# A change to a kernel

A Trainium2 kernel in Tile. Each change is traced through the code before it is run; then its result is given, and at the end why.

## The inputs

From the reference program:

~~~python
kernel_name = 'mk_conv_preact_d2_conv_nhwc96_8543c6'
~~~

The reference program's inputs, by name, type and shape:

~~~text
x: float32 [16, 64, 64, 96]
L0_conv_W1: float32 [384, 96]
L0_conv_b1: float32 [384]
L0_conv_W2: float32 [96, 384]
L0_conv_b2: float32 [96]
L0_conv_coef: float32 [384, 3]
L1_conv_in_proj_w: float32 [384, 96]
L1_conv_conv_w: float32 [192, 1, 3, 3]
L1_conv_conv_b: float32 [192]
L1_conv_x_proj_weight: float32 [4, 38, 192]
L1_conv_dt_projs_weight: float32 [4, 192, 6]
L1_conv_dt_projs_bias: float32 [4, 192]
L1_conv_A_logs: float32 [768, 16]
L1_conv_Ds: float32 [768]
L1_conv_out_norm_w: float32 [192]
L1_conv_out_norm_b: float32 [192]
L1_conv_out_proj_w: float32 [96, 192]
~~~

## The kernel

This version passes the check below. Parts that the changes do not touch are left out, as marked.

~~~python
from contextlib import ExitStack
import numpy as np
import concourse.bass as bass
import concourse.tile as tile
from concourse import mybir
from concourse._compat import with_exitstack
F32 = mybir.dt.float32
AF = mybir.ActivationFunctionType
ALU = mybir.AluOpType
AX = mybir.AxisListType
PSUM = bass.MemoryType.PSUM
C = 96
HW = 64
L = HW * HW
UPS = 2 * HW
HB = 3
DI = 2 * C
NS = 16
ND = 4
RANK = 6
T = 1024
NT = L // T
NQ = 4
QT = T // NQ
TB = 512
GEPS = 1e-5
NEPS = 1e-5
BOTH = "natural_log_exp_and_others"
POS = 3 * 8 * 6 * NQ
SLICES = 476
PSLICES = 60
@with_exitstack
def tile_two_blocks(
    ctx: ExitStack, tc: tile.TileContext,
    x, w1, w1t, b1, w2t, b2, coef, inpt, convw, convb, xpt, dtw, alog, dsk, onw, onb, opt,
    up, down, fold, ident, gmask, pmat, bumps, out,
):
    nc = tc.nc
    B = x.shape[0]
    const = ctx.enter_context(tc.tile_pool(name="const", bufs=1))
    dram = ctx.enter_context(tc.tile_pool(name="dram", bufs=2, space=bass.MemoryType.DRAM))
    dimg = ctx.enter_context(tc.tile_pool(name="dimg", bufs=3, space=bass.MemoryType.DRAM))
    def load(src, name):
        t = const.tile(list(src.shape), F32, name=name)
        nc.sync.dma_start(out=t, in_=src)
        return t
    w1t_s = load(w1t, "w1t_s")
    b1_s = load(b1, "b1_s")
    up_s = load(up, "up_s")
    down_s = load(down, "down_s")
# ... lines 51 to 58 left out
    pmat_s = load(pmat, "pmat_s")
    zwt_s = const.tile([C, DI], F32, name="zwt_s")
    nc.sync.dma_start(out=zwt_s, in_=inpt[:, DI:2 * DI])
    one_s = const.tile([128, 1], F32, name="one_s")
    nc.gpsimd.memset(one_s, 1.0)
    eps_g = const.tile([128, 1], F32, name="eps_g")
    nc.gpsimd.memset(eps_g, GEPS)
    eps_n = const.tile([128, 1], F32, name="eps_n")
    nc.gpsimd.memset(eps_n, NEPS)
    mean_s = const.tile([128, C], F32, name="mean_s")
    nc.gpsimd.memset(mean_s, 1.0 / DI)
    w2c_s = const.tile([128, HB, C], F32, name="w2c_s")
    mt_s = const.tile([C, C], F32, name="mt_s")
    cb_s = const.tile([C, 1], F32, name="cb_s")
    wtap_s = const.tile([C, 9, DI], F32, name="wtap_s")
    pd_s = const.tile([128, 2, DI], F32, name="pd_s")
    ow_s = const.tile([128, 2, C], F32, name="ow_s")
    ob_s = const.tile([128, 2, C], F32, name="ob_s")
    with tc.tile_pool(name="setup", bufs=1) as sp, tc.tile_pool(name="setup_ps", bufs=1, space=PSUM) as spp:
        w1_r = sp.tile([128, HB, C], F32, name="w1_r")
        nc.sync.dma_start(out=w1_r, in_=w1)
        w2_r = sp.tile([128, HB, C], F32, name="w2_r")
        nc.sync.dma_start(out=w2_r, in_=w2t)
        cf = sp.tile([128, HB, 3], F32, name="cf")
        nc.sync.dma_start(out=cf, in_=coef)
        b2_r = sp.tile([C, 1], F32, name="b2_r")
        nc.sync.dma_start(out=b2_r, in_=b2)
        w2c1 = sp.tile([128, HB, C], F32, name="w2c1")
        cv = sp.tile([128, HB], F32, name="cv")
# ... lines 88 to 93 left out
        m_ps = spp.tile([C, C], F32, name="m_ps")
# ... lines 95 to 97 left out
        cb_ps = spp.tile([C, 1], F32, name="cb_ps")
# ... lines 99 to 101 left out
        inx = sp.tile([C, DI], F32, name="inx")
        nc.sync.dma_start(out=inx, in_=inpt[:, 0:DI])
        cw = sp.tile([C, 9, DI], F32, name="cw")
# ... lines 105 to 109 left out
        dsk_r = sp.tile([128, 2, ND], F32, name="dsk_r")
        nc.sync.dma_start(out=dsk_r, in_=dsk)
        dsum = sp.tile([128, 2], F32, name="dsum")
        nc.vector.tensor_reduce(dsum, dsk_r, AX.X, ALU.add)
        nc.vector.memset(dsum[0:64, 1:2], 1.0)
        on_r = sp.tile([128, 2, 2], F32, name="on_r")
        nc.sync.dma_start(out=on_r[:, :, 0], in_=onw)
        nc.sync.dma_start(out=on_r[:, :, 1], in_=onb)
        op_r = sp.tile([128, 2, C], F32, name="op_r")
# ... lines 119 to 123 left out
    b16 = ctx.enter_context(tc.tile_pool(name="b16", bufs=1))
    b18 = ctx.enter_context(tc.tile_pool(name="b18", bufs=1))
    b12 = ctx.enter_context(tc.tile_pool(name="b12", bufs=1))
    b2p = ctx.enter_context(tc.tile_pool(name="b2", bufs=11))
    small = ctx.enter_context(tc.tile_pool(name="small", bufs=1))
    lin = const.tile([C, C], F32, name="lin")
    banks = []
    def bank(shape, name):
        return banks[-1].tile(shape, F32, name=name, tag="bank")
    def piece(shape, name):
        return b2p.tile(shape, F32, name=name, tag="piece")
    def norm(xt):
        s = small.tile([C, 8], F32, name="gs")
# ... lines 137 to 145 left out
        junk8 = small.tile([C, 8], F32, name="junk8")
        nmean = small.tile([C, 1], F32, name="nmean")
        nc.scalar.activation(junk8, m_ps, AF.Identity, scale=-1.0, accum_out=nmean)
        s2 = small.tile([C, 8], F32, name="gs2")
# ... lines 150 to 160 left out
        var = small.tile([C, 1], F32, name="var")
        nc.scalar.activation(junk8, v_ps, AF.Identity, accum_out=var)
        rg = small.tile([C, 1], F32, name="rg")
        nc.scalar.activation(var, var, AF.Ln, bias=eps_g[0:C])
        nc.scalar.activation(rg, var, AF.Exp, scale=-0.5)
        nb = small.tile([C, 1], F32, name="nb")
        yield
        nc.vector.tensor_mul(nb, nmean, rg)
        yield
        return rg, nb
    def front(mi):
        x_c = x[mi].rearrange("h c w -> c h w")
        x_h = x[mi]
        made = image[mi] = {
            "xs": dimg.tile([3, 128, L], F32, name="xs_d"),
            "z": dimg.tile([DI, L], F32, name="z_d"),
            "x1": dimg.tile([C, L], F32, name="x1_d"),
        }
        xt = b16.tile([C, L], F32, name="xt", tag="b16")
        nc.scalar.dma_start(out=xt.rearrange("c (h w) -> c h w", w=HW), in_=x_c)
        for _ in range(4):
            yield
        rg, nb = yield from norm(xt)
        nc.scalar.activation(lin, mt_s, AF.Identity, scale=rg)
        k_ps = bank([C, 1], "k_ps")
        nc.tensor.matmul(k_ps, lhsT=mt_s, rhs=nb, start=True, stop=True)
        yield
        shift = small.tile([C, 1], F32, name="shift")
        nc.vector.tensor_add(shift, k_ps, cb_s)
        nc.vector.tensor_add(lin, lin, ident_s[0:C, 0:C])
        yield
        s_d = dram.tile([UPS, C, HW], F32, name="s_d")
        def fetch_x(cg):
            xr = []
            for i in range(2):
                t = piece([128, 8, HW], "xr")
                for a in range(2):
                    c0 = 48 * a + 16 * cg + 8 * i
                    nc.sync.dma_start(out=t[64 * a:64 * a + 64], in_=x_h[:, c0:c0 + 8, :])
                xr.append(t)
            return xr
        for p0 in range(0, UPS, 32):
            t1 = b18.tile([HW, 32, C], F32, name="t1", tag="b18")
            t2 = b12.tile([UPS, 32, C], F32, name="t2", tag="b12")
            xr = fetch_x(0)
            for _ in range(3):
                yield
            for cg in range(3):
                u_ps = [bank([HW, 16, 32], "u_ps") for _ in range(2)]
                for k in range(16):
                    for a in range(2):
                        on = slice(64 * a, 64 * a + 64)
                        nc.tensor.matmul(
                            u_ps[a][:, k, :], lhsT=xr[k // 8][on, k % 8, :], rhs=up_s[on, p0:p0 + 32],
                            start=True, stop=True,
                        )
                    if k == 7:
                        yield
                if cg < 2:
                    xr = fetch_x(cg + 1)
                yield
                for a in range(2):
                    c0 = 48 * a + 16 * cg
                    nc.scalar.copy(t1[:, :, c0:c0 + 16].rearrange("w p c -> w c p"), u_ps[a])
                    yield
            def widen(g):
                ps = bank([C, 4, UPS], "xu_ps")
                for p in range(4):
                    nc.tensor.matmul(
                        ps[:, p, :], lhsT=t1[:, 4 * g + p, :], rhs=up_s[0:HW, :], start=True, stop=True
                    )
                return ps
            def normed(ps):
                xu = piece([C, 4, UPS], "xu")
                nc.scalar.activation(xu, ps, AF.Identity, scale=rg, bias=nb)
                return xu
            xu_ps = widen(0)
            yield
            xu = normed(xu_ps)
            yield
            o_last = None
            for g in range(8):
                h_ps, hsq = [None] * HB, [None] * HB
                for j in range(HB + 1):
                    if j:
                        hsq[j - 1] = piece([128, 4 * UPS], "hsq")
                        nc.scalar.activation(hsq[j - 1], h_ps[j - 1], AF.Square, bias=b1_s[:, j - 1:j])
                    elif o_last is not None:
                        nc.scalar.copy(*o_last)
                    if j < HB:
                        h_ps[j] = bank([128, 4 * UPS], "h_ps")
                        nc.tensor.matmul(
                            h_ps[j], lhsT=w1t_s[:, 128 * j:128 * (j + 1)],
                            rhs=xu.rearrange("c p q -> c (p q)"), start=True, stop=True,
                        )
                    elif g < 7:
                        xu_ps = widen(g + 1)
                    yield
                o_ps = bank([UPS, 4, C], "o_ps")
                for p in range(4):
                    if p == 2:
                        yield
                    for j in range(HB):
                        nc.tensor.matmul(
                            o_ps[:, p, :], lhsT=hsq[j][:, UPS * p:UPS * (p + 1)], rhs=w2c_s[:, j, :],
                            start=(j == 0), stop=(j == HB - 1),
                        )
                    if p == 1 and g < 7:
                        xu_next = normed(xu_ps)
                row = 4 * g
                o_last = t2[:, row:row + 4, :], o_ps
                if g < 7:
                    xu = xu_next
                yield
            nc.scalar.copy(*o_last)
            yield
            d_ps, sd = {}, {}
            for cg in range(3 + 2):
                if cg < 3:
                    d_ps[cg] = bank([128, 8, HW], "d_ps")
                    for k in range(8):
                        for e in range(4):
                            nc.tensor.matmul(
                                d_ps[cg][32 * e:32 * e + 32, k, :], lhsT=t2[:, :, 32 * cg + 8 * e + k], rhs=down_s,
                                start=True, stop=True,
                            )
                if cg - 2 in sd:
                    for e in range(4):
                        c0 = 32 * (cg - 2) + 8 * e
                        nc.sync.dma_start(out=s_d[p0:p0 + 32, c0:c0 + 8, :], in_=sd[cg - 2][32 * e:32 * e + 32])
                if cg - 1 in d_ps:
                    sd[cg - 1] = piece([128, 8, HW], "sd")
                    nc.scalar.copy(sd[cg - 1], d_ps.pop(cg - 1))
                yield
        s = [
            b12.tile([UPS, C, 32], F32, name="s0", tag="b12"), b18.tile([UPS, C, 32], F32, name="s1", tag="b18")
        ]
        for _ in range(2):
            yield
        for i in range(2):
            nc.scalar.dma_start(out=s[i], in_=s_d[:, :, 32 * i:32 * i + 32])
        for _ in range(8):
            yield
        x1 = xt
        x1v = x1.rearrange("c (h w) -> c w h", w=HW)
        done = None
        for j0 in range(0, HW + 8, 8):
            if done is not None:
                nc.scalar.activation(x1v[:, j0 - 8:j0, :], done, AF.Identity, bias=shift)
            if j0 < HW:
                done = bank([C, 8, HW], "e_ps")
                nc.tensor.matmul(
                    done, lhsT=lin, rhs=x1v[:, j0:j0 + 8, :], start=True, stop=False, skip_group_check=True
                )
                for j in range(8):
                    nc.tensor.matmul(
                        done[:, j, :], lhsT=s[j0 // 32][:, :, (j0 + j) % 32], rhs=down_s, start=False, stop=True,
                        skip_group_check=True,
                    )
            yield
        nc.scalar.dma_start(out=made["x1"], in_=x1)
        rg, nb = yield from norm(x1)
        xgp = b18.tile([C, HW + 2, HW + 2], F32, name="xgp", tag="b18")
        for edge in (xgp[:, 0, :], xgp[:, HW + 1, :], xgp[:, 1:HW + 1, 0], xgp[:, 1:HW + 1, HW + 1]):
            nc.vector.memset(edge, 0.0)
        for t in range(8):
            nc.scalar.activation(
                xgp[:, 8 * t + 1:8 * t + 9, 1:HW + 1],
                x1[:, TB * t:TB * t + TB].rearrange("c (h w) -> c h w", w=HW), AF.Identity, scale=rg, bias=nb,
            )
            yield
        for i, n, tiles, both in ((0, 128, 8, 0), (1, 64, 4, 4)):
            col = b16.tile([128, tiles * TB], F32, name="col", tag="b16")
            parts = [(n * k, t0) for k, t0 in enumerate((0, both)[:128 // n])]
            turned = None
            def turn(t, row, z):
                nc.scalar.copy(
                    col.rearrange("c (w h) -> c h w", w=HW)[:, 8 * t:8 * t + 8, :],
                    row.rearrange("c (h w) -> c h w", w=HW),
                )
                for p, t0 in parts:
                    cols = slice(TB * (t + t0), TB * (t + t0) + TB)
                    nc.sync.dma_start(out=made["xs"][2 * i, 0:n, cols], in_=row[p:p + n])
                    nc.sync.dma_start(out=made["z"][128 * i:128 * i + n, cols], in_=z[p:p + n])
            for t in range(tiles):
                c_ps = bank([128, 8, HW], "c_ps")
                for tap in range(9):
                    dy, dx = divmod(tap, 3)
                    for p, t0 in parts:
                        h0 = 8 * (t + t0) + dy
                        nc.tensor.matmul(
                            c_ps[p:p + n], lhsT=wtap_s[:, tap, 128 * i:128 * i + n],
                            rhs=xgp[:, h0:h0 + 8, dx:dx + HW], start=(tap == 0), stop=(tap == 8),
                            skip_group_check=True,
                        )
                    if tap == 2 and turned is not None:
                        turn(*turned)
                    if tap % 3 == 2 and tap < 8:
                        yield
                z_ps = bank([128, 8, HW], "z_ps")
                for p, t0 in parts:
                    h0 = 8 * (t + t0) + 1
                    nc.tensor.matmul(
                        z_ps[p:p + n], lhsT=zwt_s[:, 128 * i:128 * i + n], rhs=xgp[:, h0:h0 + 8, 1:HW + 1],
                        start=True, stop=True, skip_group_check=True,
                    )
                yield
                row, z = piece([128, TB], "row"), piece([128, TB], "z")
                nc.scalar.activation(row, c_ps.rearrange("c h w -> c (h w)"), AF.Silu, bias=convb_s[:, i:i + 1])
                nc.scalar.activation(z, z_ps.rearrange("c h w -> c (h w)"), AF.Silu)
                nc.scalar.preload_act_table_set(BOTH)
                turned = t, row, z
                yield
            turn(*turned)
            yield
            if i == 0:
                nc.scalar.dma_start(out=made["xs"][1], in_=col)
            else:
                for p, t0 in parts:
                    to = made["xs"][2, 64:128, :].rearrange("c (w h) -> c w h", h=HW)
                    nc.scalar.dma_start(
                        out=to[:, :, 8 * t0:8 * t0 + 32], in_=col[p:p + n].rearrange("c (w h) -> c w h", w=HW)
                    )
    def finish(mi):
        y_d, xs_d, z_d, x1_d = (image[mi][k] for k in ("y", "xs", "z", "x1"))
        ycol = [b18.tile([128, L], F32, name="ycol0", tag="b18"), b16.tile([64, L], F32, name="ycol1", tag="b16")]
        nc.scalar.dma_start(out=ycol[0], in_=y_d[1, 0:128, :])
        nc.scalar.dma_start(out=ycol[1], in_=y_d[1, 128:DI, :])
        def fetch_y(t):
            cols = slice(TB * t, TB * t + TB)
            y0, u0, yu = piece([128, TB], "y0"), piece([128, TB], "u0"), piece([128, TB], "yu")
            nc.sync.dma_start(out=y0, in_=y_d[0, 0:128, cols])
            nc.sync.dma_start(out=u0, in_=xs_d[0, :, cols])
            nc.sync.dma_start(out=yu[0:64], in_=y_d[0, 128:DI, cols])
            nc.sync.dma_start(out=yu[64:128], in_=xs_d[2, 0:64, cols])
            return y0, u0, yu
        ahead = fetch_y(0)
        for _ in range(6):
            yield
        tail = None
        for t in range(8):
            cols = slice(TB * t, TB * t + TB)
            y0, u0, yu = ahead
            yc, sq, yz = [], [], []
            for ob, n in ((0, 128), (1, 64)):
                oc = slice(128 * ob, 128 * ob + n)
                y_ps = bank([n, 8, HW], "yc")
                for i, (w, of) in enumerate(((pmat_s[:, 0, oc], y0), (pd_s[:, 0, oc], u0), (pd_s[:, 1, oc], yu))):
                    nc.tensor.matmul(
                        y_ps, lhsT=w, rhs=of.rearrange("c (h w) -> c h w", w=HW), start=(i == 0), stop=False
                    )
                if tail is not None:
                    tail = next(tail, None) and tail
                if ob == 1:
                    sq.append(piece([128, TB], "sq"))
                    nc.scalar.activation(sq[0], yc[0], AF.Square)
                yield
                for i in range(2):
                    nc.tensor.matmul(
                        y_ps, lhsT=pmat_s[0:128 if i == 0 else 64, i, oc],
                        rhs=ycol[i].rearrange("c (w h) -> c h w", h=HW)[:, 8 * t:8 * t + 8, :],
                        start=False, stop=(i == 1),
                    )
                if tail is not None:
                    tail = next(tail, None) and tail
                if ob == 0:
                    z0, z1, xt = piece([128, TB], "z0"), piece([64, TB], "z1"), piece([C, TB], "xt")
                    nc.sync.dma_start(out=z0, in_=z_d[0:128, cols])
                    nc.sync.dma_start(out=z1, in_=z_d[128:DI, cols])
                    nc.sync.dma_start(out=xt, in_=x1_d[:, cols])
                else:
                    yz.append(piece([128, TB], "yz"))
                    nc.vector.tensor_mul(yz[0], yc[0], z0)
                yc.append(y_ps.rearrange("c h w -> c (h w)"))
                yield
            v_ps = bank([C, TB], "v_ps")
            sq.append(piece([64, TB], "sq"))
            nc.scalar.activation(sq[1], yc[1], AF.Square)
            nc.tensor.matmul(v_ps, lhsT=mean_s, rhs=sq[0], start=True, stop=False)
            yield
            yz.append(piece([64, TB], "yz"))
            nc.vector.tensor_mul(yz[1], yc[1], z1)
            nc.tensor.matmul(v_ps, lhsT=mean_s[0:64], rhs=sq[1], start=False, stop=True)
            if t < 7:
                ahead = fetch_y(t + 1)
            yield
            r = piece([C, TB], "r")
            nc.scalar.activation(r, v_ps, AF.Ln, bias=eps_n[0:C])
            nc.scalar.activation(r, r, AF.Exp, scale=-0.5)
            o_ps = bank([C, TB], "o_ps")
            for i, n in ((0, 128), (1, 64)):
                nc.tensor.matmul(o_ps, lhsT=ow_s[0:n, i, :], rhs=yz[i], start=(i == 0), stop=(i == 1))
            yield
            e_ps = bank([C, TB], "oe_ps")
            for i, (w, of) in enumerate(((ob_s[:, 0, :], z0), (ob_s[0:64, 1, :], z1), (ident_s[0:C, 0:C], xt))):
                nc.tensor.matmul(e_ps, lhsT=w, rhs=of, start=(i == 0), stop=False)
            nc.vector.tensor_mul(r, o_ps, r)
            yield
            def end(r, e_ps, cols):
                nc.tensor.matmul(e_ps, lhsT=ident_s[0:C, 0:C], rhs=r, start=False, stop=True)
                yield True
                o = piece([C, TB], "o")
                nc.scalar.copy(o, e_ps)
                yield True
                nc.sync.dma_start(out=out[mi, :, cols], in_=o)
            tail = end(r, e_ps, cols)
        for _ in tail:
            yield
# ... lines 469 to 472 left out
    def scan():
        with ExitStack() as es:
            pj = es.enter_context(tc.tile_pool(name="sc_pj", bufs=1))
            up_ = es.enter_context(tc.tile_pool(name="sc_u", bufs=3))
            cp = es.enter_context(tc.tile_pool(name="sc_bc", bufs=5))
            p3 = es.enter_context(tc.tile_pool(name="sc_3", bufs=3))
            p4 = es.enter_context(tc.tile_pool(name="sc_4", bufs=4))
            p2 = es.enter_context(tc.tile_pool(name="sc_2", bufs=2))
            yp = es.enter_context(tc.tile_pool(name="sc_y", bufs=1))
            stp = es.enter_context(tc.tile_pool(name="sc_st", bufs=2))
            banks.append(es.enter_context(tc.tile_pool(name="b_ps", bufs=2, space=PSUM)))
            aps = es.enter_context(tc.tile_pool(name="sc_aps", bufs=2, space=PSUM))
            yps = es.enter_context(tc.tile_pool(name="sc_yps", bufs=1, space=PSUM))
            gps = es.enter_context(tc.tile_pool(name="sc_gps", bufs=1, space=PSUM))
            def project(mi, pair, lc, out):
                out["rows"] = rows = dram.tile([2, 2 * NS, T], F32, name="rows")
                out["delta"] = [dram.tile([128, T], F32, name=f"delta_d{v}") for v in range(3)]
                out["dtu"] = [dram.tile([128, T], F32, name=f"dtu_d{v}") for v in range(3)]
                xs_d = image[mi]["xs"]
                for t in range(0, T, TB):
                    u = []
                    for v in range(3):
                        uv = up_.tile([128, TB], F32, name="u")
# ... lines 496 to 499 left out
                    pp = gps.tile([128, TB], F32, name="pp", tag="g")
# ... lines 501 to 503 left out
                    pr = pj.tile([128, TB], F32, name="pr")
                    nc.scalar.activation(pr, pp, AF.Identity, bias=bumps_s)
                    for i, v in enumerate((0, 2, 1)):
                        if i == 0:
                            yield
                        s = gps.tile([128, TB], F32, name="s", tag="g")
# ... lines 510 to 516 left out
                        e = pj.tile([128, TB], F32, name="e")
                        d = pj.tile([128, TB], F32, name="d")
# ... lines 519 to 530 left out
                        dtu = pj.tile([128, TB], F32, name="dtu")
                        delta = pj.tile([128, TB], F32, name="delta")
# ... lines 533 to 538 left out
            def fetch(what, ctx, bi, e):
                v, s0, r = blocks[bi]
                t = (p4 if what == "dtu" else p3).tile([128, T], F32, name=what)
                nc.sync.dma_start(
                    out=t,
                    in_=ctx[what][v][32 * (s0 + e):32 * (s0 + e) + 32, :].unsqueeze(1).to_broadcast([32, NQ, T]),
                )
                return t
            def fetch_bc(ctx, r, j):
                got = []
                for what in range(2):
                    t = cp.tile([128, T], F32, name="bt" if what == 0 else "ct")
                    first = NS * what + NQ * j
                    nc.sync.dma_start(
                        out=t, in_=ctx["rows"][r, first:first + NQ, :].unsqueeze(0).to_broadcast([32, NQ, T])
                    )
                    got.append(t)
                return got
            ypart = {}
            def fetch_y0(lc, bi):
                y0 = yp.tile([128, 2 * QT], F32, name="y0")
                nc.sync.dma_start(out=y0, in_=ypart[lc, bi])
                return y0
# ... lines 562 to 570 left out
            def group(n, e):
                st, bi, _ = units[n]
                v, s0, r = blocks[bi]
                return 2 * steps[st][1] + r, s0 + e if v < 2 else 4 + e
            das, bs, hcs = {}, {}, {}
            def decay(n, e):
                k, g = group(n, e)
                da = aps.tile([128, T], F32, name="da")
                nc.scalar.activation(da, ops["delta", n // NQ, e], AF.Exp, scale=a_s[:, k, g, units[n][2]:units[n][2] + 1])
                das[n, e] = da
            def drive(n, e):
                b = p3.tile([128, T], F32, name="b")
                nc.gpsimd.tensor_mul(b, ops["dtu", n // NQ, e], bc[blocks[units[n][1]][2], units[n][2]][0])
                bs[n, e] = b
            def recur(n, e, out):
                st, bi, j = units[n]
                pair = steps[st][1]
                da, b = das.pop((n, e)), bs.pop((n, e))
                before = 0.0 if st % NT == 0 else states[bi][0][:, e, j:j + 1]
                if pair == 0:
                    nc.vector.tensor_tensor_scan(out, da, b, before, ALU.mult, ALU.add)
                else:
                    nc.vector.tensor_tensor_scan(out[:, ::-1], da[:, ::-1], b[:, ::-1], before, ALU.mult, ALU.add)
            def keep(n, e, h, copy):
                st, bi, j = units[n]
                if st % NT < NT - 1:
                    end = h[:, T - 1:T] if steps[st][1] == 0 else h[:, 0:1]
                    copy(states[bi][1][:, e, j:j + 1], end)
            def read_out(n):
                st, bi, j = units[n]
                _, pair, lc = steps[st]
                if j == 0:
                    ys[n // NQ] = yps.tile([128, 2, QT], F32, name="y")
# ... lines 604 to 616 left out
            def store(n):
                st, bi, _ = units[n]
                mi, pair, lc = steps[st]
                v, s0, r = blocks[bi]
                yt = yp.tile([128, 2, QT], F32, name="yt")
                nc.scalar.copy(yt, ys.pop(n // NQ))
                yield
                if pair == 0:
                    part = dram.tile([128, 2 * QT], F32, name="part", tag=f"part{lc}_{bi}")
                    ypart[lc, bi] = part
                    nc.sync.dma_start(out=part, in_=yt.rearrange("p e t -> p (e t)"))
                else:
                    g = s0 if v < 2 else 4
                    for q in range(NQ):
                        first = T * lc + QT * q
# ... lines 632 to 637 left out
            class Background:
                def __init__(self, gen, slices, positions):
                    self.gen, self.slices, self.positions, self.at, self.n = gen, slices, positions, 0, 0
                def slot(self):
                    self.at += 1
                    if self.gen is not None and self.n * self.positions < self.at * self.slices:
                        self.n += 1
                        if next(self.gen, 0) == 0:
                            self.gen = None
                def drain(self):
                    while self.gen is not None:
                        self.n += 1
                        if next(self.gen, 0) == 0:
                            self.gen = None
            nothing = Background(None, 0, 1)
            ahead_gen = behind_gen = step_gen = nothing
            def slot():
                step_gen.slot()
                (ahead_gen if ahead_gen.gen is not None else behind_gen).slot()
            for e in range(2):
                drive(0, e)
                decay(0, e)
            last = len(units) - 1
            storing = None
            for n, (st, bi, j) in enumerate(units):
                mi, pair, lc = steps[st]
                v, s0, r = blocks[bi]
                m = n // NQ
                if n % per_image == 0:
                    image[mi]["y"] = dram.tile([2, DI, L], F32, name="y_d")
                    behind_gen.drain()
                    ahead_gen = behind_gen = nothing
                    if mi + 1 < B:
                        ahead_gen = Background(front(mi + 1), SLICES, POS)
                elif n % per_image == 2 and mi > 0:
                    behind_gen = Background(finish(mi - 1), SLICES, POS)
                if j == 0:
                    if bi == 0 and st + 1 < len(steps):
                        if steps[st + 1][0] > mi:
                            ahead_gen.drain()
                        step_gen = Background(project(*steps[st + 1], ctxs[st + 1]), PSLICES, 62)
                    new = stp.tile([128, 2, NQ], F32, name="new", tag=f"st{bi}")
# ... lines 680 to 700 left out
                hc = p2.tile([128, T], F32, name="hc")
# ... lines 702 to 711 left out
                h = p2.tile([128, T], F32, name="h")
                recur(n, 1, h)
                keep(n, 1, h, nc.vector.tensor_copy)
                if n < last:
                    decay(n + 1, 1)
                if n and units[n - 1][2] == NQ - 1:
                    storing = store(n - 1)
                    next(storing)
                nc.gpsimd.tensor_mul(h, h, bc[r, j][1])
                hcs[n, 1] = h
                slot()
                if storing is not None:
                    next(storing, 0)
                    storing = None
                if bi == 2:
                    bc[1, j] = fetch_bc(ctxs[st], 1, j)
                elif bi == len(blocks) - 1 and st + 1 < len(steps):
                    bc[0, j] = fetch_bc(ctxs[st + 1], 0, j)
            read_out(last)
            for _ in store(last):
                pass
            behind_gen.drain()
            banks.pop()
    with tc.manual_schedule():
        with tc.tile_pool(name="first_ps", bufs=8, space=PSUM) as pool:
            banks.append(pool)
            for _ in front(0):
                pass
            banks.pop()
        scan()
        with tc.tile_pool(name="last_ps", bufs=8, space=PSUM) as pool:
            banks.append(pool)
            for _ in finish(B - 1):
                pass
            banks.pop()
def _low_pass(n, edge):
    r = np.zeros(n)
    lo = n // 4
    r[:lo] = 1.0
    r[n - lo + 1:] = 1.0
    r[lo] = r[n - lo] = edge
    k = np.arange(n)
    return (np.cos(2 * np.pi * (np.outer(k, k) % n) / n) @ r) / n
def _constants():
    p, j = np.arange(UPS)[:, None], np.arange(HW)[None, :]
    up = 2.0 * _low_pass(UPS, 1.0)[(p - 2 * j) % UPS]
    down = _low_pass(UPS, 0.5)[(2 * j - p) % UPS]
    c = np.arange(C)
    p128, c32 = np.arange(128), np.arange(32)
    bumps = np.zeros((128, 1))
    bumps[[2 * NS + RANK, 64 + 2 * NS + RANK]] = 1.0
    made = {
        "up": np.concatenate([up.T, up.T]),
        "down": down,
        "fold": p128[:, None] // NQ == c32[None, :],
        "ident": np.eye(128),
        "gmask": (c[:, None] // 3 == c[None, :] // 3) / (3.0 * L),
        "pmat": _blocks(np.eye(DI) - 1.0 / DI),
        "bumps": bumps,
    }
    return {k: np.ascontiguousarray(v, dtype=np.float32) for k, v in made.items()}
def _blocks(a):
    return np.stack([a[0:128], np.concatenate([a[128:], a[128:]])], axis=1)
def _layout(i):
    xpt = np.zeros((128, 2, 3, 128), np.float32)
    dtw = np.zeros((128, 2, 3, 128), np.float32)
    xw = i["L1_conv_x_proj_weight"]
    for k in range(ND):
        p, o = k // 2, 64 * (k % 2)
        rows = np.concatenate([xw[k, RANK:], xw[k, :RANK]]).T
        xpt[:, p, k % 2, o:o + 2 * NS + RANK] = rows[0:128]
        xpt[o:o + 64, p, 2, o:o + 2 * NS + RANK] = rows[128:]
        steps = np.concatenate([i["L1_conv_dt_projs_weight"][k].T, i["L1_conv_dt_projs_bias"][k][None, :]])
        at = slice(o + 2 * NS, o + 2 * NS + RANK + 1)
        dtw[at, p, k % 2, :] = steps[:, 0:128]
        dtw[at, p, 2, o:o + 64] = steps[:, 128:]
    alog = i["L1_conv_A_logs"].reshape(ND, DI // 32, 32, NQ, NQ).transpose(2, 4, 0, 1, 3)
    w1, w2 = i["L0_conv_W1"], i["L0_conv_W2"]
# ... lines 790 to 810 left out
def kernel(**inputs):
# ... lines 812 to 814 left out
    B = arrays["x"].shape[0]
    nc = bacc.Bacc("TRN2", target_bir_lowering=False, num_devices=1)
    args = {
        k: nc.dram_tensor(f"in_{k}", a.shape, mybir.dt.from_np(a.dtype), kind="ExternalInput").ap()
        for k, a in arrays.items()
    }
    args["out"] = nc.dram_tensor("out_0", (B, C, L), F32, kind="ExternalOutput").ap()
# ... lines 822 to 827 left out
~~~

## The check

Each version is built for the chip and then run in the instruction-level simulator with its race detector on. The run must end, and the outputs must be finite and agree with the reference within bounds. A version can fail by a data race, a semaphore race, a deadlock, NaN or inf, wrong values, a read of memory that it has not written, or a refusal by the build. The simulator fills memory that was never written with NaN and refuses most reads of bytes that still belong to an earlier tile. Tile gives a tile its slot at its first write; tiles of one tag take their slots in the order in which the code first writes them, while other ready work may be reordered; a deadlock over slots is found when the kernel is built. The race detector takes semaphore waits and drains, with what follows from them, as order. Queue order serves between TensorE's matmuls and transposes, except in the row-tile case below; on another engine it does not order a compute instruction's write after an earlier compute instruction's read, whatever the distance. It also counts as data races, when nothing orders them, two engines on one PSUM bank and 32-partition quadrant, reads included; two matmuls from different row tiles of one tiling mode into one bank and quadrant; and two Pool instructions in which different Q7 cores both read or both write the same 16 partitions, the cores being counted from each operand's start partition. A wait on an engine's compute instruction covers its earlier compute instructions. Most reads of SBUF or PSUM bytes last written under another tensor's name are refused, padding included.

## Change 1, to the kernel above

~~~diff
--- before.py
+++ after.py
@@ -12,7 +12,9 @@
 C = 96
 HW = 64
 L = HW * HW
-UPS = 2 * HW
+UPS = 100
+PP = 25
+PG = 5
 HB = 3
 DI = 2 * C
 NS = 16
@@ -189,7 +191,7 @@
         nc.vector.tensor_add(shift, k_ps, cb_s)
         nc.vector.tensor_add(lin, lin, ident_s[0:C, 0:C])
         yield
-        s_d = dram.tile([UPS, C, HW], F32, name="s_d")
+        s_d = dram.tile([2, UPS, C, 32], F32, name="s_d")
         def fetch_x(cg):
             xr = []
             for i in range(2):
@@ -199,19 +201,19 @@
                     nc.sync.dma_start(out=t[64 * a:64 * a + 64], in_=x_h[:, c0:c0 + 8, :])
                 xr.append(t)
             return xr
-        for p0 in range(0, UPS, 32):
-            t1 = b18.tile([HW, 32, C], F32, name="t1", tag="b18")
-            t2 = b12.tile([UPS, 32, C], F32, name="t2", tag="b12")
+        for p0 in range(0, UPS, PP):
+            t1 = b18.tile([HW, PP, C], F32, name="t1", tag="b18")
+            t2 = b12.tile([UPS, PP, C], F32, name="t2", tag="b12")
             xr = fetch_x(0)
             for _ in range(3):
                 yield
             for cg in range(3):
-                u_ps = [bank([HW, 16, 32], "u_ps") for _ in range(2)]
+                u_ps = [bank([HW, 16, PP], "u_ps") for _ in range(2)]
                 for k in range(16):
                     for a in range(2):
                         on = slice(64 * a, 64 * a + 64)
                         nc.tensor.matmul(
-                            u_ps[a][:, k, :], lhsT=xr[k // 8][on, k % 8, :], rhs=up_s[on, p0:p0 + 32],
+                            u_ps[a][:, k, :], lhsT=xr[k // 8][on, k % 8, :], rhs=up_s[on, p0:p0 + PP],
                             start=True, stop=True,
                         )
                     if k == 7:
@@ -221,17 +223,17 @@
                 yield
                 for a in range(2):
                     c0 = 48 * a + 16 * cg
-                    nc.scalar.copy(t1[:, :, c0:c0 + 16].rearrange("w p c -> w c p"), u_ps[a])
+                    nc.scalar.copy(t1[:, :, c0:c0 + 16], u_ps[a].rearrange("w c p -> w p c"))
                     yield
             def widen(g):
-                ps = bank([C, 4, UPS], "xu_ps")
-                for p in range(4):
+                ps = bank([C, PG, UPS], "xu_ps")
+                for p in range(PG):
                     nc.tensor.matmul(
-                        ps[:, p, :], lhsT=t1[:, 4 * g + p, :], rhs=up_s[0:HW, :], start=True, stop=True
+                        ps[:, p, :], lhsT=t1[:, PG * g + p, :], rhs=up_s[0:HW, :], start=True, stop=True
                     )
                 return ps
             def normed(ps):
-                xu = piece([C, 4, UPS], "xu")
+                xu = piece([C, PG, UPS], "xu")
                 nc.scalar.activation(xu, ps, AF.Identity, scale=rg, bias=nb)
                 return xu
             xu_ps = widen(0)
@@ -239,25 +241,25 @@
             xu = normed(xu_ps)
             yield
             o_last = None
-            for g in range(8):
+            for g in range(PP // PG):
                 h_ps, hsq = [None] * HB, [None] * HB
                 for j in range(HB + 1):
                     if j:
-                        hsq[j - 1] = piece([128, 4 * UPS], "hsq")
+                        hsq[j - 1] = piece([128, PG * UPS], "hsq")
                         nc.scalar.activation(hsq[j - 1], h_ps[j - 1], AF.Square, bias=b1_s[:, j - 1:j])
                     elif o_last is not None:
                         nc.scalar.copy(*o_last)
                     if j < HB:
-                        h_ps[j] = bank([128, 4 * UPS], "h_ps")
+                        h_ps[j] = bank([128, PG * UPS], "h_ps")
                         nc.tensor.matmul(
                             h_ps[j], lhsT=w1t_s[:, 128 * j:128 * (j + 1)],
                             rhs=xu.rearrange("c p q -> c (p q)"), start=True, stop=True,
                         )
-                    elif g < 7:
+                    elif g < PP // PG - 1:
                         xu_ps = widen(g + 1)
                     yield
-                o_ps = bank([UPS, 4, C], "o_ps")
-                for p in range(4):
+                o_ps = bank([UPS, PG, C], "o_ps")
+                for p in range(PG):
                     if p == 2:
                         yield
                     for j in range(HB):
@@ -265,11 +267,11 @@
                             o_ps[:, p, :], lhsT=hsq[j][:, UPS * p:UPS * (p + 1)], rhs=w2c_s[:, j, :],
                             start=(j == 0), stop=(j == HB - 1),
                         )
-                    if p == 1 and g < 7:
+                    if p == 1 and g < PP // PG - 1:
                         xu_next = normed(xu_ps)
-                row = 4 * g
-                o_last = t2[:, row:row + 4, :], o_ps
-                if g < 7:
+                row = PG * g
+                o_last = t2[:, row:row + PG, :], o_ps
+                if g < PP // PG - 1:
                     xu = xu_next
                 yield
             nc.scalar.copy(*o_last)
@@ -281,16 +283,19 @@
                     for k in range(8):
                         for e in range(4):
                             nc.tensor.matmul(
-                                d_ps[cg][32 * e:32 * e + 32, k, :], lhsT=t2[:, :, 32 * cg + 8 * e + k], rhs=down_s,
+                                d_ps[cg][32 * e:32 * e + PP, k, :], lhsT=t2[:, :, 32 * cg + 8 * e + k], rhs=down_s,
                                 start=True, stop=True,
                             )
                 if cg - 2 in sd:
                     for e in range(4):
                         c0 = 32 * (cg - 2) + 8 * e
-                        nc.sync.dma_start(out=s_d[p0:p0 + 32, c0:c0 + 8, :], in_=sd[cg - 2][32 * e:32 * e + 32])
+                        nc.sync.dma_start(
+                            out=s_d[:, p0:p0 + PP, c0:c0 + 8, :].rearrange("i p c j -> p i (c j)"),
+                            in_=sd[cg - 2][32 * e:32 * e + PP].rearrange("p i c j -> p i (c j)"),
+                        )
                 if cg - 1 in d_ps:
-                    sd[cg - 1] = piece([128, 8, HW], "sd")
-                    nc.scalar.copy(sd[cg - 1], d_ps.pop(cg - 1))
+                    sd[cg - 1] = piece([128, 2, 8, 32], "sd")
+                    nc.scalar.copy(sd[cg - 1].rearrange("p i c j -> p c i j"), d_ps.pop(cg - 1).rearrange("p c (i j) -> p c i j", i=2))
                 yield
         s = [
             b12.tile([UPS, C, 32], F32, name="s0", tag="b12"), b18.tile([UPS, C, 32], F32, name="s1", tag="b18")
@@ -298,19 +303,22 @@
         for _ in range(2):
             yield
         for i in range(2):
-            nc.scalar.dma_start(out=s[i], in_=s_d[:, :, 32 * i:32 * i + 32])
+            nc.scalar.dma_start(out=s[i], in_=s_d[i])
         for _ in range(8):
             yield
         x1 = xt
-        x1v = x1.rearrange("c (h w) -> c w h", w=HW)
+        x1v = x1.rearrange("c (h w) -> c h w", w=HW)
         done = None
         for j0 in range(0, HW + 8, 8):
             if done is not None:
-                nc.scalar.activation(x1v[:, j0 - 8:j0, :], done, AF.Identity, bias=shift)
+                nc.scalar.activation(
+                    x1v[:, :, j0 - 8:j0], done.rearrange("c w h -> c h w"), AF.Identity, bias=shift
+                )
             if j0 < HW:
                 done = bank([C, 8, HW], "e_ps")
                 nc.tensor.matmul(
-                    done, lhsT=lin, rhs=x1v[:, j0:j0 + 8, :], start=True, stop=False, skip_group_check=True
+                    done.rearrange("c w h -> c h w"), lhsT=lin, rhs=x1v[:, :, j0:j0 + 8], start=True, stop=False,
+                    skip_group_check=True,
                 )
                 for j in range(8):
                     nc.tensor.matmul(
@@ -335,8 +343,8 @@
             turned = None
             def turn(t, row, z):
                 nc.scalar.copy(
-                    col.rearrange("c (w h) -> c h w", w=HW)[:, 8 * t:8 * t + 8, :],
-                    row.rearrange("c (h w) -> c h w", w=HW),
+                    col.rearrange("c (w h) -> c w h", w=HW)[:, :, 8 * t:8 * t + 8],
+                    row.rearrange("c (h w) -> c w h", w=HW),
                 )
                 for p, t0 in parts:
                     cols = slice(TB * (t + t0), TB * (t + t0) + TB)
@@ -378,9 +386,12 @@
             else:
                 for p, t0 in parts:
                     to = made["xs"][2, 64:128, :].rearrange("c (w h) -> c w h", h=HW)
-                    nc.scalar.dma_start(
-                        out=to[:, :, 8 * t0:8 * t0 + 32], in_=col[p:p + n].rearrange("c (w h) -> c w h", w=HW)
-                    )
+                    for w0 in range(0, HW, 16):
+                        nc.sync.dma_start(
+                            out=to[:, w0:w0 + 16, 8 * t0:8 * t0 + 32],
+                            in_=col[p:p + n].rearrange("c (w h) -> c w h", w=HW)[:, w0:w0 + 16, :],
+                        )
+                        yield
     def finish(mi):
         y_d, xs_d, z_d, x1_d = (image[mi][k] for k in ("y", "xs", "z", "x1"))
         ycol = [b18.tile([128, L], F32, name="ycol0", tag="b18"), b16.tile([64, L], F32, name="ycol1", tag="b16")]
@@ -401,6 +412,10 @@
         for t in range(8):
             cols = slice(TB * t, TB * t + TB)
             y0, u0, yu = ahead
+            z0, z1, xt = piece([128, TB], "z0"), piece([64, TB], "z1"), piece([C, TB], "xt")
+            nc.sync.dma_start(out=z0, in_=z_d[0:128, cols])
+            nc.sync.dma_start(out=z1, in_=z_d[128:DI, cols])
+            nc.sync.dma_start(out=xt, in_=x1_d[:, cols])
             yc, sq, yz = [], [], []
             for ob, n in ((0, 128), (1, 64)):
                 oc = slice(128 * ob, 128 * ob + n)
@@ -417,18 +432,13 @@
                 yield
                 for i in range(2):
                     nc.tensor.matmul(
-                        y_ps, lhsT=pmat_s[0:128 if i == 0 else 64, i, oc],
-                        rhs=ycol[i].rearrange("c (w h) -> c h w", h=HW)[:, 8 * t:8 * t + 8, :],
+                        y_ps.rearrange("c h w -> c w h"), lhsT=pmat_s[0:128 if i == 0 else 64, i, oc],
+                        rhs=ycol[i].rearrange("c (w h) -> c w h", h=HW)[:, :, 8 * t:8 * t + 8],
                         start=False, stop=(i == 1),
                     )
                 if tail is not None:
                     tail = next(tail, None) and tail
-                if ob == 0:
-                    z0, z1, xt = piece([128, TB], "z0"), piece([64, TB], "z1"), piece([C, TB], "xt")
-                    nc.sync.dma_start(out=z0, in_=z_d[0:128, cols])
-                    nc.sync.dma_start(out=z1, in_=z_d[128:DI, cols])
-                    nc.sync.dma_start(out=xt, in_=x1_d[:, cols])
-                else:
+                if ob == 1:
                     yz.append(piece([128, TB], "yz"))
                     nc.vector.tensor_mul(yz[0], yc[0], z0)
                 yc.append(y_ps.rearrange("c h w -> c (h w)"))
@@ -444,7 +454,7 @@
             if t < 7:
                 ahead = fetch_y(t + 1)
             yield
-            r = piece([C, TB], "r")
+            r = sq[0][0:C]
             nc.scalar.activation(r, v_ps, AF.Ln, bias=eps_n[0:C])
             nc.scalar.activation(r, r, AF.Exp, scale=-0.5)
             o_ps = bank([C, TB], "o_ps")
@@ -643,9 +653,10 @@
                     if self.gen is not None and self.n * self.positions < self.at * self.slices:
                         self.n += 1
                         if next(self.gen, 0) == 0:
-                            self.gen = None
+                            self.gen = None; print('end',self.n,self.at,self.slices)
                 def drain(self):
                     while self.gen is not None:
+                        print('draining',self.n)
                         self.n += 1
                         if next(self.gen, 0) == 0:
                             self.gen = None
@@ -744,18 +755,15 @@
             for _ in finish(B - 1):
                 pass
             banks.pop()
-def _low_pass(n, edge):
-    r = np.zeros(n)
-    lo = n // 4
-    r[:lo] = 1.0
-    r[n - lo + 1:] = 1.0
-    r[lo] = r[n - lo] = edge
-    k = np.arange(n)
-    return (np.cos(2 * np.pi * (np.outer(k, k) % n) / n) @ r) / n
+def _rows(edge):
+    p, j = np.arange(UPS)[:, None], np.arange(HW)[None, :]
+    k = np.arange(1, HW // 2 + 1)
+    weight = np.where(k == HW // 2, edge, 1.0)
+    at = (p * HW - j * UPS) % (UPS * HW)
+    return 1.0 + 2.0 * np.cos(2 * np.pi * ((at[:, :, None] * k) % (UPS * HW)) / (UPS * HW)) @ weight
 def _constants():
-    p, j = np.arange(UPS)[:, None], np.arange(HW)[None, :]
-    up = 2.0 * _low_pass(UPS, 1.0)[(p - 2 * j) % UPS]
-    down = _low_pass(UPS, 0.5)[(2 * j - p) % UPS]
+    up = _rows(1.0) / HW
+    down = _rows(0.5) / UPS
     c = np.arange(C)
     p128, c32 = np.arange(128), np.arange(32)
     bumps = np.zeros((128, 1))
~~~

### Trace

1. The diff, hunk by hunk:
 - Constants: `UPS` 128→100, with `PP = 25` and `PG = 5`.
 - `s_d` becomes DRAM [2, 100, 96, 32].
 - The p0 loop steps by 25. `t1` is [64,25,96] (tag b18), `t2` is [100,25,96] (tag b12), `u_ps` is [64,16,25] (tag bank).
 - The copy `u_ps`→`t1` is turned from "w c p" to "w p c" on the read side.
 - `widen`/`normed` use [96,5,100], tags bank and piece.
 - The g loop has 5 trips. `h_ps` and `hsq` are [128,500], `o_ps` is [100,5,96].
 - `d_ps` matmuls write `32 * e:32 * e + PP`. `sd` is [128,2,8,32], and its DMAs take 25 partitions per e.
 - The `s` loads read `s_d[i]`. `x1v` is now h-major, and the `done` matmul writes through a transposed view.
 - `turn` permutes its loops. The `xs[2]` store is split in four on sync, with yields.
 - `finish`: `z0, z1, xt` are fetched earlier, `y_ps` is written through a view, and `r` becomes `sq[0][0:C]`.
 - `Background` gains prints. `_rows` replaces `_low_pass`.

2. Is the resampling on 100 points still the reference's? The old `up` is (1/64)(1 + 2·Σcos for k=1..31 + 2·cos 32) at p/128 − j/64. `_rows(1.0) / HW` gives the same sum at p/100 − j/64. `down` carries weight 0.5 at k=32 and 1/100 in place of 1/128. The nonlinearity is `AF.Square`, so input frequencies up to 32 give products up to 64. On 100 points 64 aliases to 36, above 32, and `down` removes it. The linear term goes through `lin` at 64 points. The values agree.

3. Shapes of the constants: `up` is concatenate of two [64,100], so `up_s` is [128,100] and `up_s[on, p0:p0 + PP]` ends at 100 for p0=75. `down_s` is [100,64], which matches lhsT with 100 partitions in both uses.

4. Bank sizes: `u_ps` is 16·25·4 = 1600 B, `xu_ps` 5·100·4 = 2000 B, `h_ps` 2000 B, `o_ps` 5·96·4 = 1920 B, `d_ps` 2048 B. All fit 2 KiB. `t1` and `t2` are 9600 B per partition; the tags already hold 12288 B (`s0`) and 17424 B (`xgp`). Space does not grow.

5. g loop, `PP // PG` = 5. For g=0, `widen(1)` takes `t1` rows 5..9. For g=4, row = 20 and rows 20..24 are written, while no widen or normed runs. All 25 rows of `t2` on 100 partitions get written. With two banks in `scan` the order is still h0, h1, h2, xu, o. The copy of `o_last` comes at j=0 of the next trip, ahead of the h that reuses its bank. In `o_ps` each p finishes its three j before the next p starts, so a cleared bit harms no open group.

6. `d_ps`, first trip p0=0, cg=0. The tile is `bank([128, 8, HW], "d_ps")`. The matmul has lhsT `t2[:, :, 32 * cg + 8 * e + k]`, shape [100, 25], and output `d_ps[cg][32 * e:32 * e + PP, k, :]`. For e=0 that is partitions 0..24, e=1 gives 32..56, e=2 gives 64..88, e=3 gives 96..120. Over k=0..7 all 512 columns are written on these partitions only. Partitions 25..31, 57..63, 89..95 and 121..127 have no writer under the name `d_ps`.

7. Who reads them? At cg=1: `nc.scalar.copy(sd[cg - 1].rearrange("p i c j -> p c i j"), d_ps.pop(cg - 1).rearrange(...))`. Neither side is cut in partitions, so ScalarE reads all 128, the 28 unwritten ones included. Could the matmul fill the rest of a quadrant? The Trainium skill's PSUM page says that on inactive partitions of a written quadrant only the bit is set and the data stays untouched. No memset of `d_ps` is in the printed code.

8. What do those partitions hold? In `front(0)` the pool has 8 banks and the tag has already served `u_ps`, `xu_ps`, `h_ps` on 128 partitions, and `o_ps` on 100. Five g trips make 15 `h_ps` tiles across 8 slots. Partitions 25..31 were therefore last written under another tile's name, and 121..127 by an `h_ps` or, failing that, by nobody. No `d_ps` tile precedes this first one. The later DMAs send only `sd[...][32 * e:32 * e + PP]`, so the junk would never reach an output, but the read itself takes place. The check refuses such a read even of padding. Before the change, 32 columns filled every quadrant.

9. Could the build stop earlier? The `sd` copy has three free dims. The `s_d` DMA views are [25,2,256] on both sides, with c and j adjacent and mergeable. The `done` view [96,64,8] covers 512 elements of one bank, and rhs `x1v[:, :, j0:j0 + 8]` is [96,64,8]. The following `start=False` matmuls add where bits are set on all 512 columns. Nothing there is illegal in the printed lines.

10. `y_ps.rearrange("c h w -> c w h")` gets [n,64,8] from a `ycol` view of the same free shape [64,8], and covers the same bytes as the `start=True` matmul. Each h, w meets its own pixel.

11. Pieces in `finish`: per t there are y0,u0,yu, z0,z1,xt, o, two sq and two yz, 11 in all with `r` folded into `sq[0]`. At `fetch_y(t + 1)` the live ones are z0,z1,xt, yz0,yz1, sq[0] and the three new, 9 of 11. At the next z fetch the old z's are released by the `e_ps` matmuls already issued. No cycle. `r` overwrites `sq[0]` only after `v_ps`, whose matmul has read it.

12. The `xs[2]` split: w0 = 0,16,32,48 covers 64 columns. The four stores plus yields remain ahead of `ahead_gen.drain()`. The prints act only at build.

13. Ranking: the one fault is the full-height copy of `d_ps`, reached on every schedule in the first p0 pass of `front(0)`, before any output. The forecast is a refused read of bytes that `d_ps` never wrote.

Verdict before the run: it reads memory that it has not written, or goes out of bounds (chance of passing: 10 in 100).

### Result

The version read memory that it had not written, or went out of bounds.

~~~text
RuntimeError: Attempt to read data for psum tensor d_ps_567 (id: 37) accessed memory that's potentially conflicting with
  - h_ps_505 (line 134, id: 29)
~~~

## Trying a fix

Steps 6 to 8 found this: d_ps_567 is the half-filled tile that `nc.scalar.copy(sd[cg - 1]...)` reads at full height, and h_ps_505 is the earlier owner of the unwritten partitions. A repair can keep the read to the `PP` rows of each `e`, which are all that the DMAs send.

~~~diff
--- before.py
+++ after.py
@@ -296,5 +296,10 @@
                 if cg - 1 in d_ps:
                     sd[cg - 1] = piece([128, 2, 8, 32], "sd")
-                    nc.scalar.copy(sd[cg - 1].rearrange("p i c j -> p c i j"), d_ps.pop(cg - 1).rearrange("p c (i j) -> p c i j", i=2))
+                    d_done = d_ps.pop(cg - 1)
+                    for e in range(4):
+                        nc.scalar.copy(
+                            sd[cg - 1][32 * e:32 * e + PP].rearrange("p i c j -> p c i j"),
+                            d_done[32 * e:32 * e + PP].rearrange("p c (i j) -> p c i j", i=2),
+                        )
                 yield
         s = [
~~~

Each of the four copies starts at 32 * e and reads the 25 partitions that the matmuls of that e wrote in all 512 columns; the DMAs read the same rows of `sd`. No tile is added, so slots and space stay as they were. The copies add ScalarE instructions. The larger risk is a fault hidden so far in later code: the `done` view, the `xs[2]` stores or the piece count in `finish`. Steps 9 to 12 favour a pass. Chance of passing: 83 in 100.

The patched version passed the check.

The run confirms that four copies of `PP` rows end the refusal and that no later fault stopped the run; the patched version was not run on a chip. It cures the fault: no unwritten partition of `d_ps` is read now, and no part of the change is given up. The price is three more ScalarE instructions per `cg`. The cause's "half-filled tile" is false: 100 of 128 partitions are written.

## Why change 1 failed

The rule comes from the stated check: most reads of SBUF or PSUM bytes last written under another tensor's name are refused, padding included. Before the change 32 columns per `e` filled every quadrant, so the full-height copy into `sd` read only bytes that `d_ps` had written; 25 columns leave seven partitions of each quadrant without a writer.

On a chip (not run), the Trainium skill's PSUM page says that inactive partitions of a written quadrant keep their data. The unpatched copy would carry stale values into `sd`, and the stores send only `32 * e:32 * e + PP`. No output would change through this read, so only the checker objects.

The trace in hindsight. The trace's forecast was right. Steps 6 and 7 decided it: 25 of 32 partitions written per quadrant, then a copy of all 128. Step 8's alternative of an earlier `h_ps` is what the message names. Step 1 shortens one turn: the old copy wrote `t1` through "w p c -> w c p", and the new one reads `u_ps` through "w c p -> w p c"; nothing in the verdict rests on it. Step 12 is false at "The four stores": for i = 1 `parts` has two entries and each gets four values of `w0`, so eight stores are issued. The first run settles that the read is refused even though those rows are never sent, and that the build did not stop the kernel first, the doubt of step 9. The patched version keeps the `done` view, the `y_ps` view, the eight stores and the `finish` pieces as the change wrote them, and passed, so none of them holds a second fault that this check finds.

To carry over. When a change makes the writers of a tile cover fewer partitions or columns than before, compare the bytes written under that tile's name with those that each reader takes, even if the extra ones are dropped later.
